# A change to a kernel

A Trainium2 kernel in Tile for eight cores. Each change is traced through the code before it is run; then its result is given, and at the end why.

## The inputs

From the reference program:

~~~python
kernel_name = 'mk_adaln_d1_jaxref_r8_0be8da'
~~~

The reference program's inputs, by name, type and shape, before any split over the cores:

~~~text
L0_attn_x: bfloat16 [8, 512, 128]
L0_attn_pre_norm_w: bfloat16 [128]
L0_attn_conv_w: bfloat16 [128, 1, 4]
L0_attn_conv_b: bfloat16 [128]
L0_attn_w_a: bfloat16 [128, 128]
L0_attn_w_i: bfloat16 [128, 128]
L0_attn_w_v: bfloat16 [128, 128]
L0_attn_out_proj_w: bfloat16 [128, 128]
L0_attn_decay_bias: bfloat16 [128]
L0_attn_ffn_norm_w: bfloat16 [128]
L0_attn_w_gate_up: bfloat16 [1024, 128]
L0_attn_w_down: bfloat16 [128, 512]
L0_ffn_gamma: bfloat16 [128]
L0_ffn_beta: bfloat16 [128]
L0_ffn_Wr: bfloat16 [128, 8]
L0_ffn_br: bfloat16 [8]
L0_ffn_W1: bfloat16 [8, 128, 512]
L0_ffn_b1: bfloat16 [8, 512]
L0_ffn_W2: bfloat16 [8, 512, 128]
L0_ffn_b2: bfloat16 [8, 128]
L0_c: bfloat16 [8, 128]
L0_wmod: bfloat16 [128, 768]
~~~

## The kernel

This version passes the check below.

~~~python
from contextlib import ExitStack
from concourse import mybir
from concourse.masks import make_identity
from concourse.replica_groups import PhysicalAddress, get_dma_mask_from_physical, logical_to_physical_core_id
F32 = mybir.dt.float32
BF = mybir.dt.bfloat16
ALU = mybir.AluOpType
ACT = mybir.ActivationFunctionType
AX = mybir.AxisListType
ET = mybir.EngineType
ALL = ("core_a", "core_b", "hbm")
LNEXP = "natural_log_exp_and_others"
def input_shard_spec():
    return {"L0_attn_x": (ALL, None, None), "L0_c": (ALL, None)}
def kernel(tc, ins, outs):
    nc = tc.nc
    pe, act, dve, pool, sp = nc.tensor, nc.scalar, nc.vector, nc.gpsimd, nc.sync
    out = outs[0]
    g = lambda k: ins[k][(slice(None),) * len(ins[k].shape)]
    with ExitStack() as es:
        sb = es.enter_context(tc.sbuf_pool(name="sb", bufs=1))
        ps = es.enter_context(tc.psum_pool(name="ps", bufs=1))
        def S(shape, dt, name):
            return sb.tile(shape, dt, name=name)
        def bank(tag, bufs, shape=(128, 512), dt=F32):
            return ps.tile(list(shape), dt, name=tag, tag=tag, bufs=bufs)
        W = lambda: bank("w", 4)
        TR = lambda: bank("tr", 1, (128, 512), BF)
        HV = lambda t_, h: t_[:, 256 * h:256 * h + 256]
        es.enter_context(tc.manual_schedule(engines={ET.PE, ET.Activation, ET.DVE, ET.Pool, ET.SP}))
        def load(t_, src, q=sp):
            q.dma_start(out=t_, in_=src)
        def col(k, q=sp):
            t_ = S([128, 1], BF, "c_" + k)
            src = g(k)
            load(t_[:], src.rearrange("a d -> d a") if len(src.shape) == 2 else src.rearrange("(d a) -> d a", a=1), q)
            return t_
        x_sb = S([128, 2, 2, 128], BF, "x_sb")
        xv = g("L0_attn_x")[0].rearrange("(h p j) d -> p h j d", p=128, j=2)
        load(x_sb[:, 0], xv[:, 0])
        load(x_sb[:, 1], xv[:, 1])
        act.preload_act_table_set(LNEXP)
        ident = S([128, 128], BF, "ident")
        make_identity(nc, ident[:])
        identf = S([128, 128], F32, "identf")
        pool.tensor_copy(identf[:], ident[:])
        wmod = S([128, 768], BF, "wmod")
        cw = S([128, 4], BF, "cw")
        wq = S([128, 3, 128], BF, "wq")
        cT = col("L0_c")
        load(wmod[:, 0:256], g("L0_wmod")[:, 0:256])
        load(wq[:, 1, :], g("L0_attn_w_a"), pool)
        load(wq[:, 0, :], g("L0_attn_w_v"))
        load(wq[:, 2, :], g("L0_attn_w_i"), pool)
        load(wmod[:, 256:768], g("L0_wmod")[:, 256:768])
        load(cw[:], g("L0_attn_conv_w").rearrange("d a k -> d (a k)"), pool)
        pnw = col("L0_attn_pre_norm_w", pool)
        cvb = col("L0_attn_conv_b")
        dcb = col("L0_attn_decay_bias")
        wo = S([128, 128], BF, "wo")
        load(wo[:], g("L0_attn_out_proj_w"))
        wgu = S([128, 2, 4, 128], BF, "wgu")
        load(wgu[:], g("L0_attn_w_gate_up").rearrange("(h p c) d -> p h c d", h=2, c=4))
        fnw = col("L0_attn_ffn_norm_w")
        wd = S([128, 128, 4], BF, "wd")
        load(wd[:], g("L0_attn_w_down").rearrange("d (p c) -> d p c", c=4))
        w1 = S([128, 8, 128, 4], BF, "w1")
        w2 = S([128, 8, 4, 128], BF, "w2")
        b1 = S([128, 8, 4], BF, "b1")
        def load_w2(lo, hi):
            load(w2[:, lo:hi], g("L0_ffn_W2")[lo:hi].rearrange("e (p c) h -> p e c h", c=4))
        def load_w1(lo, hi):
            load(w1[:, lo:hi], g("L0_ffn_W1")[lo:hi].rearrange("e d (p c) -> d e p c", c=4))
        load_w2(0, 2)
        load(b1[:], g("L0_ffn_b1").rearrange("e (p c) -> p e c", c=4))
        bet = col("L0_ffn_beta")
        load_w1(0, 4)
        load_w1(4, 8)
        load_w2(2, 4)
        load_w2(4, 8)
        gam = col("L0_ffn_gamma")
        wr = S([128, 8], BF, "wr")
        load(wr[:], g("L0_ffn_Wr"))
        b2 = S([8, 128], BF, "b2")
        load(b2[:], g("L0_ffn_b2"))
        br = S([128, 8], BF, "br")
        load(br[:], g("L0_ffn_br").rearrange("(a e) -> a e", a=1).to_broadcast([128, 8]))
        om = S([128, 128], BF, "om")
        dve.memset(om[:], 1.0 / 128)
        junk = S([128, 512], BF, "junk")
        dve.memset(junk[:], 0.0)
        eln = S([128, 1], F32, "eln")
        dve.memset(eln[:], 1e-5)
        erm = S([128, 1], F32, "erm")
        dve.memset(erm[:], 1e-6)
        hnT = S([128, 515], BF, "hnT")
        dve.memset(hnT[:, 0:3], 0.0)
        tmask = S([32, 4], F32, "tmask")
        ones1 = S([1, 128], BF, "ones1")
        dve.memset(ones1[:], 1.0)
        mhalf = S([128, 2], F32, "mhalf")
        pool.memset(mhalf[:], -0.5)
        onesc = S([128, 256], F32, "onesc")
        pool.memset(onesc[:], 1.0)
        dcb3 = S([128, 3], F32, "dcb3")
        pool.memset(dcb3[:], 0.0)
        rb1 = S([128, 8, 4], BF, "rb1")
        Cm = S([128, 128], BF, "Cm")
        pool.tensor_tensor(Cm[:], ident[:], om[:], op=ALU.subtract)
        pieces = [(0, 2), (2, 4)]
        every = [S([128, 8, 128 * (b - a)], BF, f"every{a}") for a, b in pieces]
        osb = lambda t: next(ev[:, 0, 128 * (t - a):128 * (t - a) + 128] for ev, (a, b) in zip(every, pieces) if a <= t < b)
        def warm(n, cols=256):
            t_ = bank("jk", 1)
            for _ in range(n):
                pe.matmul(t_[:, 0:cols], om[:], junk[:, 0:cols], start=True, stop=True)
        warm(12)
        xs = lambda h, j: x_sb[:, h, j, :]
        mv = S([128, 2, 2, 2], F32, "mv")
        st = S([128, 2, 2, 6], F32, "st")
        lnv = S([128, 2, 2], F32, "lnv")
        rs = S([128, 2, 2], F32, "rs")
        z = S([128, 2, 2, 128], F32, "z")
        ce_ = S([128, 1], F32, "ce_")
        sc_ = S([128, 1], BF, "sc_")
        mod = S([128, 6], F32, "mod")
        sa, ca, ga, sb_, cb, gb = [mod[:, i:i + 1] for i in range(6)]
        def stats(h):
            for j in range(2):
                dve.bn_stats(st[:, h, j, :], xs(h, j))
            for j in range(2):
                dve.bn_aggr(mv[:, h, j, :], st[:, h, j, :])
        def rstd(h):
            act.activation(lnv[:, h], mv[:, h, :, 1], ACT.Ln, bias=eln[:])
            act.activation(rs[:, h], lnv[:, h], ACT.Exp, scale=-0.5)
        hT = S([128, 512], F32, "hT")
        hb = S([128, 512], BF, "hb")
        sq = S([128, 2, 2, 128], BF, "sq")
        rr = S([128, 2, 2], F32, "rr")
        tj = lambda ap: ap.rearrange("d (p j) -> d j p", j=2)
        zps, m1 = [None, None], [None, None]
        def znorm(h, j):
            dve.tensor_scalar(z[:, h, j], xs(h, j), mv[:, h, j, 0:1], rs[:, h, j:j + 1], op0=ALU.subtract, op1=ALU.mult)
        def ztr(h):
            zps[h] = W()
            for j in range(2):
                pe.transpose(zps[h][:, j * 128:(j + 1) * 128], z[:, h, j], identf[:])
        def hmod(h):
            act.activation(sq[:, h].rearrange("d j p -> d (j p)"), zps[h][:, 0:256], ACT.Square, scale=ca, bias=sa)
            dve.tensor_scalar(tj(HV(hT, h)), zps[h][:, 0:256].rearrange("d (j p) -> d j p", j=2), ca, sa, op0=ALU.mult, op1=ALU.add)
        def rms1_stats(h):
            m1[h] = W()
            for j in range(2):
                pe.matmul(m1[h][:, j:j + 1], sq[:, h, j], om[:, 0:1], start=True, stop=True)
            act.activation(rr[:, h], m1[h][:, 0:2], ACT.Ln, bias=erm[:])
        def rms1_rows(h):
            for j in range(2):
                pe.matmul(tj(HV(m1[h], 1))[:, j], rr[:, h, j:j + 1].to_broadcast([128, 128]), identf[:], start=True, stop=True)
            dve.tensor_tensor(hnT[:, 3 + 256 * h:259 + 256 * h], HV(hT, h), HV(m1[h], 1), op=ALU.mult)
        for j in range(2):
            dve.bn_stats(st[:, 0, j, :], xs(0, j))
        for j in range(2):
            dve.bn_aggr(mv[:, 0, j, :], st[:, 0, j, :])
        act.activation(ce_[:], cT[:], ACT.Exp, scale=-1.0)
        rstd(0)
        dve.bn_stats(st[:, 1, 0, :], xs(1, 0))
        dve.bn_stats(st[:, 1, 1, :], xs(1, 1))
        dve.tensor_scalar(ce_[:], ce_[:], 1.0, None, op0=ALU.add)
        dve.bn_aggr(mv[:, 1, 0, :], st[:, 1, 0, :])
        dve.reciprocal(ce_[:], ce_[:])
        dve.bn_aggr(mv[:, 1, 1, :], st[:, 1, 1, :])
        rstd(1)
        dve.tensor_tensor(sc_[:], ce_[:], cT[:], op=ALU.mult)
        for h in range(2):
            for j in range(2):
                znorm(h, j)
        xT = S([128, 512], BF, "xT")
        xtp = ps.tile([128, 512], BF, name="xo", tag="xo", bufs=2)
        for h in range(2):
            for j in range(2):
                pe.transpose(xtp[:, 256 * h + 128 * j:256 * h + 128 * j + 128], xs(h, j), ident[:])
        mp = W()
        mpb = bank("xo", 2)
        def modcol(i, o):
            one = i in (1, 4)
            pe.matmul(o, wmod[:, 128 * i:128 * i + 128], sc_[:], start=True, stop=not one)
            if one:
                pe.matmul(o, ones1[:], ones1[:, 0:1], start=False, stop=True)
        wqp = TR()
        for j in range(3):
            pe.transpose(wqp[:, j * 128:(j + 1) * 128], wq[:, j, :], ident[:])
        for i in range(2):
            modcol(i, mp[:, i:i + 1])
        wqT = S([128, 3, 128], BF, "wqT")
        act.copy(wqT[:].rearrange("p a b -> p (a b)"), wqp[:, 0:384])
        act.copy(mod[:, 0:2], mp[:, 0:2])
        ztr(0)
        ztr(1)
        for i in range(2, 6):
            modcol(i, mpb[:, i:i + 1])
        scw = S([128, 4], F32, "scw")
        dve.tensor_tensor(scw[:], cw[:], pnw[:].to_broadcast([128, 4]), op=ALU.mult)
        wk = S([128, 4, 3, 128], BF, "wk")
        def taps(k):
            dve.tensor_scalar(wk[:, k].rearrange("p a b -> p (a b)"), wqT[:].rearrange("p a b -> p (a b)"), scw[:, k:k + 1], None, op0=ALU.mult)
        pool.tensor_copy(dcb3[:, 1:2], dcb[:])
        taps(0)
        taps(1)
        dve.tensor_copy(mod[:, 2:6], mpb[:, 2:6])
        hmod(0)
        hmod(1)
        warm(2)
        rms1_stats(0)
        bp = W()
        for j in range(3):
            pe.matmul(bp[:, j:j + 1], wqT[:, j, :], cvb[:], start=True, stop=True)
        act.activation(rr[:, 0], rr[:, 0], ACT.Exp, scale=-0.5)
        rms1_stats(1)
        act.activation(rr[:, 1], rr[:, 1], ACT.Exp, scale=-0.5)
        act.preload_act_table_set("sigmoid_and_others")
        warm(3)
        taps(2)
        taps(3)
        bias = S([128, 3], F32, "bias")
        rms1_rows(0)
        dve.tensor_tensor(bias[:], bp[:, 0:3], dcb3[:], op=ALU.add)
        warm(1)
        rms1_rows(1)
        dve.reduce_sum(tmask[:], identf[0:32, 0:32].rearrange("p (t e) -> p t e", t=4), axis=AX.X)
        act.copy(xT[:].rearrange("d (h p j) -> d h j p", h=2, j=2), xtp[:].rearrange("d (h j p) -> d h j p", h=2, j=2))
        woT = S([128, 4, 128], BF, "woT")
        sgn = S([128, 2], F32, "sgn")
        m2 = mod[:, 2:6:3]
        pool.tensor_scalar(sgn[:], m2, 0.0, 2.0, op0=ALU.is_ge, op1=ALU.mult)
        pool.tensor_scalar(sgn[:], sgn[:], -1.0, None, op0=ALU.add)
        pool.tensor_tensor(m2, m2, sgn[:], op=ALU.mult)
        pool.tensor_scalar(m2, m2, 0.25, None, op0=ALU.max)
        pool.tensor_tensor(m2, m2, sgn[:], op=ALU.mult)
        gs = S([128, 2], BF, "gs")
        pool.tensor_copy(gs[:, 0:1], gb)
        pool.tensor_tensor(gs[:, 1:2], gb, sb_, op=ALU.mult)
        sbc = S([128, 1], BF, "sbc")
        pool.tensor_copy(sbc[:], sb_)
        Mcb = S([128, 128], BF, "Mcb")
        dga = S([128, 128], BF, "dga")
        dgaC = S([128, 128], BF, "dgaC")
        dve.tensor_scalar(dgaC[:], Cm[:], ga, None, op0=ALU.mult)
        dve.tensor_scalar(Mcb[:], Cm[:], cb, None, op0=ALU.mult)
        dve.tensor_scalar(dga[:], ident[:], ga, None, op0=ALU.mult)
        gc = S([128, 1], F32, "gc")
        pool.tensor_tensor(gc[:], gb, cb, op=ALU.mult)
        fnwf = S([128, 1], F32, "fnwf")
        gamf = S([128, 1], F32, "gamf")
        betB = S([128, 128], BF, "betB")
        b1f = S([128, 8, 4], F32, "b1f")
        N0 = S([128, 128], BF, "N0")
        Ng = S([128, 128], BF, "Ng")
        wdN = S([128, 4, 128], BF, "wdN")
        csm = S([128, 1], BF, "csm")
        De = S([128, 1], F32, "De")
        csg = S([128, 1], F32, "csg")
        a = S([128, 512], F32, "a")
        ig = S([128, 512], F32, "ig")
        iv = S([128, 512], F32, "iv")
        a2 = S([128, 512], F32, "a2")
        def gate(h, j, q, c0=0):
            for k in range(4):
                pe.matmul(q[:, c0:c0 + 256], wk[:, k, j, :], hnT[:, k + 256 * h:k + 256 * h + 256], start=(k == 0), stop=(k == 3))
            return q
        qa0 = gate(0, 1, W())
        qa1 = gate(1, 1, W())
        qi0 = gate(0, 2, W())
        qi1 = gate(1, 2, W())
        gp = bank("xo", 2)
        for i in range(2):
            pe.matmul(gp[:, 128 * i:128 * i + 128], gs[:, i:i + 1].to_broadcast([128, 128]), ident[:], start=True, stop=True)
        pe.matmul(gp[:, 256:257], Cm[:], sbc[:], start=True, stop=True)
        pe.matmul(gp[:, 384:512], Cm[:], Mcb[:], start=True, stop=True)
        qv = bank("tr", 1)
        for h in range(2):
            gate(h, 0, qv, 256 * h)
        wop = bank("xo", 2)
        pe.matmul(wop[:, 0:128], wo[:], ident[:], start=True, stop=True)
        pe.matmul(wop[:, 128:256], wo[:], dgaC[:], start=True, stop=True)
        pe.matmul(wop[:, 256:384], wo[:], dga[:], start=True, stop=True)
        gpa = S([128, 257], BF, "gpa")
        gbb, sgb = gpa[:, 0:128], gpa[:, 128:256]
        csb = S([128, 1], F32, "csb")
        act.activation(HV(a, 0), qa0[:, 0:256], ACT.Sigmoid, bias=bias[:, 1:2])
        act.activation(HV(a, 1), qa1[:, 0:256], ACT.Sigmoid, bias=bias[:, 1:2])
        act.activation(HV(ig, 0), qi0[:, 0:256], ACT.Sigmoid, bias=bias[:, 2:3])
        act.activation(HV(ig, 1), qi1[:, 0:256], ACT.Sigmoid, bias=bias[:, 2:3])
        act.copy(N0[:], gp[:, 384:512])
        act.copy(gpa[:], gp[:, 0:257])
        act.preload_act_table_set("sqrt_and_others")
        ac = S([128, 512], F32, "ac")
        cd = S([128, 512], F32, "cd")
        w = S([128, 512], F32, "w_")
        s_ = S([128, 512], F32, "s_")
        rec = S([128, 512], BF, "rec")
        def decay(h):
            for n in range(4):
                if h == 0 and n % 2 == 0:
                    dve.tensor_scalar(HV(ac, n // 2), HV(a, n // 2), 1e-10, None, op0=ALU.max)
                c0 = 256 * h + 64 * n
                dve.tensor_tensor_scan(cd[:, c0:c0 + 64], ac[:, c0:c0 + 64], onesc[:, 0:64], 1e10, op0=ALU.mult, op1=ALU.mult)
        decay(0)
        decay(1)
        for h in range(2):
            pool.tensor_tensor(HV(a2, h), HV(a, h), HV(a, h), op=ALU.mult)
        pool.tensor_scalar(Ng[:], N0[:], ga, None, op0=ALU.mult)
        for h in range(2):
            pool.tensor_copy(HV(hb, h), HV(hT, h))
        pool.tensor_copy(fnwf[:], fnw[:])
        pool.tensor_copy(csb[:], gpa[:, 256:257])
        pool.tensor_scalar(csm[:], gpa[:, 256:257], 2.0 / 128, None, op0=ALU.mult)
        for h in range(2):
            dve.scalar_tensor_tensor(HV(iv, h), HV(qv, h), bias[:, 0:1], HV(ig, h), op0=ALU.add, op1=ALU.mult)
        wguT = S([128, 2, 4, 128], BF, "wguT")
        wdT = S([128, 4, 128], BF, "wdT")
        wdTc = S([128, 4, 128], BF, "wdTc")
        wgp = [ps.tile([128, 512], BF, name="w", tag="w", bufs=4), ps.tile([128, 512], BF, name="xo", tag="xo", bufs=2)]
        wdp = bank("tr", 1)
        for hf in range(2):
            for c in range(4):
                pe.transpose(wgp[hf][:, c * 128:(c + 1) * 128], wgu[:, hf, c, :], ident[:])
        pe.matmul(wop[:, 384:512], wo[:], Ng[:], start=True, stop=True)
        warm(4)
        for c in range(4):
            pe.matmul(wdp[:, c * 128:(c + 1) * 128], wd[:, :, c], dgaC[:], start=True, stop=True)
        for h in range(2):
            act.activation(HV(w, h), HV(a2, h), ACT.Sqrt, scale=-1.0, bias=1.0)
        act.copy(woT[:].rearrange("p a b -> p (a b)"), wop[:])
        def wgu_ev(h):
            act.activation(wguT[:, h].rearrange("p a b -> p (a b)"), wgp[h][:], ACT.Copy, scale=fnwf[:])
        wgu_ev(0)
        wdp3 = bank("xo", 2)
        for c in range(4):
            pe.matmul(wdp3[:, c * 128:(c + 1) * 128], wd[:, :, c], Ng[:], start=True, stop=True)
        wgu_ev(1)
        act.copy(wdN[:].rearrange("p a b -> p (a b)"), wdp3[:])
        for h in range(2):
            dve.scalar_tensor_tensor(HV(cd, h), HV(cd, h), 1.0, HV(iv, h), op0=ALU.min, op1=ALU.mult)
        for h in range(2):
            dve.scalar_tensor_tensor(HV(s_, h), HV(w, h), 1e-4, HV(cd, h), op0=ALU.max, op1=ALU.mult)
        dve.tensor_tensor_scan(HV(rec, 0), HV(ac, 0), HV(s_, 0), 0.0, op0=ALU.mult, op1=ALU.add)
        dve.tensor_tensor_scan(HV(rec, 1), HV(ac, 1), HV(s_, 1), rec[:, 255:256], op0=ALU.mult, op1=ALU.add)
        w2g = S([128, 8, 4, 128], BF, "w2g")
        def scale_w2(es):
            for e in es:
                pool.tensor_tensor(w2g[:, e], w2[:, e], gbb.unsqueeze(1).to_broadcast([128, 4, 128]), op=ALU.mult)
        scale_w2(range(1))
        pool.tensor_copy(betB[:], bet[:].to_broadcast([128, 128]))
        pool.tensor_scalar(rb1[:], b1[:], 0.0, None, op0=ALU.max)
        scale_w2(range(1, 6))
        pool.tensor_copy(gamf[:], gam[:])
        pool.tensor_tensor(csg[:], csb[:], gamf[:], op=ALU.mult)
        for ev in every:
            pool.memset(ev[:, 1:8], 0.0)
        sq2 = S([128, 512], BF, "sq2")
        hn2T = S([128, 512], BF, "hn2T")
        x1s, m2, xos = [], [], []
        def xo_pre(h):
            xo = bank("xo", 2)
            xos.append(xo)
            pe.matmul(xo[:, 0:256], dgaC[:], HV(hb, h), start=True, stop=False)
            pe.matmul(xo[:, 0:256], Cm[:], HV(xT, h), start=False, stop=False)
            pe.matmul(xo[:, 0:256], woT[:, 1], HV(rec, h), start=False, stop=False)
        gq = [None, None]
        def g_pre(h):
            q = gq[h] = W() if h else bank("jk", 1)
            pe.matmul(q[:, 0:256], Ng[:], HV(hb, h), start=True, stop=False)
            pe.matmul(q[:, 0:256], N0[:], HV(xT, h), start=False, stop=False)
            pe.matmul(q[:, 0:256], woT[:, 3], HV(rec, h), start=False, stop=False)
        tk = lambda ap, h, j: tj(HV(ap, h))[:, j, :]
        bs = [None]
        def bs_mm(h, lhs, rhs, stop=False):
            for j in range(2):
                t = 2 * h + j
                pe.matmul(bs[0][:, t * 128:(t + 1) * 128], lhs(j), rhs(j), start=False, stop=stop)
        for h in range(2):
            x1s.append(W())
            m2.append(W())
            pe.matmul(x1s[h][:, 0:256], ident[:], HV(hb, h), start=True, stop=False)
        b1ps = bank("jk", 1)
        b1v = b1ps[:, 0:32].rearrange("p (a b) -> p a b", a=8)
        pe.matmul(b1v, ident[:], b1[:], start=True, stop=False)
        def b1mm(es):
            for e in es:
                for c in range(4):
                    pe.matmul(b1v[:, e, c:c + 1], w1[:, e, :, c], bet[:], start=False, stop=False)
        b1mm(range(4))
        pe.matmul(x1s[0][:, 0:256], woT[:, 0], HV(rec, 0), start=False, stop=True)
        ces = [(e, c) for e in range(8) for c in range(4)]
        def cemm(n):
            for _ in range(n):
                e, c = ces.pop(0)
                pe.matmul(cp[:, e:e + 1], w2g[:, e, c, :], rb1[:, e, c:c + 1], start=(c == 0), stop=(c == 3))
        rt = S([128, 4], F32, "rt")
        x1c = S([128, 512], F32, "x1c")
        def rms2_stats(h):
            for c in range(2):
                k = 256 * h + 128 * c
                pe.matmul(m2[h][:, c:c + 1], sq2[:, k:k + 128], om[:, 0:1], start=True, stop=True)
            act.activation(rt[:, 2 * h:2 * h + 2], m2[h][:, 0:2], ACT.Sqrt, bias=erm[:])
        def rms2_rows(h):
            dve.reciprocal(rt[:, 2 * h:2 * h + 2], rt[:, 2 * h:2 * h + 2])
            for c in range(2):
                pe.matmul(m2[h][:, 256 + 128 * c:384 + 128 * c], rt[:, 2 * h + c:2 * h + c + 1].to_broadcast([128, 128]), identf[:], start=True, stop=True)
        def rms2_apply(h):
            dve.tensor_tensor(HV(hn2T, h), HV(x1c, h), m2[h][:, 256:512], op=ALU.mult)
        act.activation(HV(sq2, 0), x1s[0][:, 0:256], ACT.Square)
        act.copy(HV(x1c, 0), x1s[0][:, 0:256])
        rms2_stats(0)
        pe.matmul(x1s[1][:, 0:256], woT[:, 0], HV(rec, 1), start=False, stop=True)
        act.activation(HV(sq2, 1), x1s[1][:, 0:256], ACT.Square)
        dve.tensor_copy(wdTc[:].rearrange("p a b -> p (a b)"), wdp[:])
        xo_pre(0)
        rms2_rows(0)
        rms2_stats(1)
        act.copy(HV(x1c, 1), x1s[1][:, 0:256])
        act.preload_act_table_set("silu_and_others")
        rms2_rows(1)
        rms2_apply(0)
        b1mm(range(4, 8))
        pe.matmul(b1ps[:, 0:32], ones1[:], junk[0:1, 0:32], start=False, stop=True)
        act.copy(b1f[:], b1v)
        wdp2 = bank("tr", 1)
        for c in range(4):
            pe.matmul(wdp2[:, c * 128:(c + 1) * 128], wd[:, :, c], dga[:], start=True, stop=True)
        rms2_apply(1)
        dve.tensor_copy(wdT[:].rearrange("p a b -> p (a b)"), wdp2[:])
        cp = bank("tr", 1)
        pe.matmul(cp[:, 16:17], csm[:].to_broadcast([128, 128]), gpa[:, 256:257], start=True, stop=True)
        dgc = S([128, 128], BF, "dgc")
        dve.tensor_scalar(dgc[:], ident[:], gc[:], None, op0=ALU.mult)
        av = S([128, 4, 512], BF, "av")
        sq3 = S([128, 512], BF, "sq3")
        sqg = S([128, 512], BF, "sqg")
        gB = S([128, 512], BF, "gB")
        hcb = S([128, 512], BF, "hcb")
        zb = S([128, 512], BF, "zb")
        zgg = S([128, 512], F32, "zgg")
        xnT = S([128, 512], BF, "xnT")
        cmp = S([128, 2, 6, 2], F32, "cmp")
        hc, stb = xos, [None, None]
        def xo_down(h, cs):
            for c in cs:
                pe.matmul(xos[h][:, 0:256], wdTc[:, c, :], HV(av[:, c], h), start=False, stop=(c == 3))
        def g_down(h, cs):
            for c in cs:
                pe.matmul(gq[h][:, 0:256], wdN[:, c, :], HV(av[:, c], h), start=False, stop=(c == 3))
        slp = S([128, 2, 256], F32, "slp")
        def glu(h, c):
            gp = W()
            pe.matmul(gp[:, 0:256], wguT[:, 0, c, :], HV(hn2T, h), start=True, stop=True)
            pe.matmul(gp[:, 256:512], wguT[:, 1, c, :], HV(hn2T, h), start=True, stop=True)
            if (h, c) == (0, 0):
                act.activation(slp[:, 0], gp[:, 0:256], ACT.Silu)
                return gp
            sl = sb.tile([128, 256], F32, name="sl", tag="sl", bufs=4)
            act.activation(sl[:], gp[:, 0:256], ACT.Silu)
            dve.tensor_tensor(HV(av[:, c], h), sl[:], gp[:, 256:512], op=ALU.mult)
        gp0 = glu(0, 0)
        glu(0, 1)
        act.copy(slp[:, 1], gp0[:, 256:512])
        pool.tensor_tensor(HV(av[:, 0], 0), slp[:, 0], slp[:, 1], op=ALU.mult)
        glu(0, 2)
        glu(0, 3)
        glu(1, 0)
        xo_pre(1)
        g_pre(0)
        glu(1, 1)
        g_pre(1)
        glu(1, 2)
        glu(1, 3)
        scale_w2(range(6, 8))
        dve.tensor_scalar(De[:], cp[:, 16:17], 0.5, 1e-5, op0=ALU.mult, op1=ALU.add)
        def b2_sq(h):
            act.activation(HV(sq3, h), hc[h][:, 0:256], ACT.Square)
            dve.tensor_copy(HV(gB, h), gq[h][:, 0:256])
            act.activation(HV(sqg, h), gq[h][:, 0:256], ACT.Square)
        def b2_stats(h):
            stb[h] = W()
            for i, (src, v) in enumerate(((sq3, om[:, 0:1]), (gB, csm[:]), (sqg, om[:, 0:1]))):
                for c in range(2):
                    k = 256 * h + 128 * c
                    pe.matmul(stb[h][:, 2 * i + c:2 * i + c + 1], src[:, k:k + 128], v, start=True, stop=True)
        def b2_rows(h, dst, k):
            for c in range(2):
                pe.matmul(dst[:, 128 * c:128 * c + 128], cmp[:, h, k, c:c + 1].to_broadcast([128, 128]), identf[:], start=True, stop=True)
        def b2_scales(h):
            A, r3, pB, t, v, r4 = [cmp[:, h, i] for i in range(6)]
            s = stb[h]
            dve.tensor_scalar(A, s[:, 0:2], 1e-5, None, op0=ALU.add)
            pool.tensor_tensor(r3, A, mhalf[:], op=ALU.pow)
            dve.reciprocal(pB, A)
            dve.tensor_tensor(pB, pB, s[:, 4:6], op=ALU.mult)
            dve.tensor_tensor(t, r3, s[:, 2:4], op=ALU.mult)
            dve.scalar_tensor_tensor(v, t, De[:], pB, op0=ALU.add, op1=ALU.add)
            b2_rows(h, s[:, 256:512], 1)
            pool.tensor_tensor(r4, v, mhalf[:], op=ALU.pow)
            dve.scalar_tensor_tensor(HV(zgg, h), HV(gB, h), gamf[:], s[:, 256:512], op0=ALU.mult, op1=ALU.mult)
        def b2_xn(h):
            p4 = W()
            b2_rows(h, p4[:, 0:256], 5)
            dve.scalar_tensor_tensor(HV(xnT, h), HV(zgg, h), csg[:], p4[:, 0:256], op0=ALU.add, op1=ALU.mult)
        def b2_z(h):
            dve.tensor_tensor(HV(zb, h), HV(hcb, h), stb[h][:, 256:512], op=ALU.mult)
        def bs_av(h, c0, c1):
            for c in range(c0, c1):
                bs_mm(h, lambda j: tk(av[:, c], h, j), lambda j: wdT[:, c, :])
        xo_down(0, range(4))
        g_down(0, range(4))
        b2_sq(0)
        xo_down(1, range(3))
        g_down(1, range(3))
        b2_stats(0)
        b2_scales(0)
        xo_down(1, (3,))
        g_down(1, (3,))
        b2_sq(1)
        act.copy(HV(hcb, 0), hc[0][:, 0:256])
        bs[0] = bank("jk", 1)
        pe.matmul(bs[0][:].rearrange("p (a b) -> p a b", a=4), om[:], sgb.unsqueeze(1).to_broadcast([128, 4, 128]), start=True, stop=False)
        bs_mm(0, lambda j: ident[:], lambda j: xs(0, j))
        b2_stats(1)
        bs_mm(1, lambda j: ident[:], lambda j: xs(1, j))
        act.copy(HV(hcb, 1), hc[1][:, 0:256])
        act.preload_act_table_set("exp_and_others")
        bs_av(0, 0, 4)
        b2_xn(0)
        b2_scales(1)
        pe.matmul(cp[:, 48:56], betB[:], wr[:], start=True, stop=True)
        pe.matmul(cp[:, 8:16], b2[:], ident[0:8, 0:8], start=True, stop=True)
        cemm(32)
        brb = S([128, 8], F32, "brb")
        ce = S([128, 8], F32, "ce")
        cb2 = S([128, 8], F32, "cb2")
        tot = S([128, 1], F32, "tot")
        ddT = S([128, 4, 8], F32, "ddT")
        dve.tensor_tensor(brb[:], cp[:, 48:56], br[:], op=ALU.add)
        b2_z(0)
        acc = S([128, 4, 128], F32, "acc")
        dd = S([32, 128], BF, "dd")
        ddd = S([32, 4, 128], BF, "ddd")
        lg = S([128, 4, 8], F32, "lg")
        t8 = S([128, 4, 8], F32, "t8")
        G = S([128, 4, 8], F32, "G")
        mk = S([128, 4, 8], F32, "mk")
        sm = S([128, 4], F32, "sm")
        GT = S([32, 128], BF, "GT")
        bc = lambda ap: ap.to_broadcast([128, 4, 8])
        lp = cp[:, 64:96]
        def logits(h):
            for j in range(2):
                t = 2 * h + j
                pe.matmul(lp[:, t * 8:t * 8 + 8], tk(xnT, h, j), wr[:], start=True, stop=True)
        def router(k):
            if k == 0:
                dve.tensor_tensor(lg[:], lp.rearrange("p (a b) -> p a b", a=4), brb[:].unsqueeze(1).to_broadcast([128, 4, 8]), op=ALU.add)
                for t in range(4):
                    dve.max(t8[:, t], lg[:, t])
            elif k == 1:
                dve.tensor_tensor(mk[:], lg[:], bc(t8[:, :, 1:2]), op=ALU.is_ge)
                dve.tensor_tensor(lg[:], lg[:], bc(t8[:, :, 0:1]), op=ALU.subtract)
            elif k == 2:
                act.activation(G[:], lg[:], ACT.Exp)
            elif k == 3:
                dve.reduce_sum(sm[:], G[:], axis=AX.X)
                dve.reciprocal(sm[:], sm[:])
                dve.tensor_tensor(G[:], G[:], mk[:], op=ALU.mult)
                dve.tensor_tensor(G[:], G[:], bc(sm[:].unsqueeze(2)), op=ALU.mult)
        h1s = {}
        def cols(hs):
            return (0, 512) if len(hs) == 2 else (256 * hs[0], 256 * hs[0] + 256)
        def up_(e, hs, on_dve=(2,), cs=range(4)):
            lo, hi = cols(hs)
            h1 = h1s[e] if e in h1s else sb.tile([128, 4, 512], BF, name="h1", tag="h1", bufs=4)
            for c in cs:
                q = W()
                pe.matmul(q[:, 0:hi - lo], w1[:, e, :, c], xnT[:, lo:hi], start=True, stop=True)
                if c in on_dve:
                    dve.tensor_scalar(h1[:, c, lo:hi], q[:, 0:hi - lo], b1f[:, e, c:c + 1], 0.0, op0=ALU.add, op1=ALU.max)
                else:
                    act.activation(h1[:, c, lo:hi], q[:, 0:hi - lo], ACT.Relu, bias=b1f[:, e, c:c + 1])
            h1s[e] = h1
        ys = {}
        def dn(e, ts, tag=None):
            h1 = h1s[e]
            if tag:
                ys[e] = bank(tag, 2 if tag == "xo" else 1)
            y = ys[e]
            for t in ts:
                for c in range(4):
                    pe.matmul(y[:, t * 128:(t + 1) * 128], tk(h1[:, c], t // 2, t % 2), w2g[:, e, c, :],
                              start=(c == 0), stop=(c == 3))
        def gating(e, hs):
            y = ys[e]
            for h in hs:
                for j in range(2):
                    t = 2 * h + j
                    dve.scalar_tensor_tensor(osb(t) if e == 7 else acc[:, t], y[:, t * 128:(t + 1) * 128], G[:, t, e:e + 1],
                                             acc[:, t], op0=ALU.mult, op1=ALU.add)
        H0, H1, HB = (0,), (1,), (0, 1)
        def gtr():
            gtp = cp[0:32, 256:384]
            pe.transpose(gtp, G[:].rearrange("p t e -> p (t e)"), identf[:])
            act.copy(GT[:], gtp)
        A, B = (0, 1), (2, 3)
        dve.tensor_copy(ce[:], cp[:, 0:8])
        dve.scalar_tensor_tensor(cb2[:], cp[:, 8:16], gb, ce[:], op0=ALU.mult, op1=ALU.add)
        up_(0, H0, (0,), (0, 2, 3))
        b2_xn(1)
        b2_z(1)
        for h in range(2):
            bs_mm(h, lambda j: tk(hb, h, j), lambda j: dga[:])
            bs_mm(h, lambda j: tk(rec, h, j), lambda j: woT[:, 2])
        bs_av(1, 0, 4)
        for h in range(2):
            bs_mm(h, lambda j: tk(zb, h, j), lambda j: dgc[:])
        up_(0, H0, (1,), (1,))
        for _ in range(6):
            pe.matmul(cp[:, 384:512], om[:], junk[:, 0:128], start=True, stop=True)
        logits(0)
        dve.reduce_sum(tot[:], cb2[:], axis=AX.X)
        dve.tensor_scalar(ddT[:], ce[:].unsqueeze(1).to_broadcast([128, 4, 8]), -1.0, tot[:], op0=ALU.mult, op1=ALU.add)
        def up(e, cs, on_dve=()):
            up_(e, HB, on_dve, cs)
        up_(0, H1, (1,))
        logits(1)
        router(0)
        up(1, (0,))
        dn(0, (0,), "xo")
        up(1, (1,), (1,))
        dn(0, (1,))
        up(1, (2, 3))
        router(1)
        pe.transpose(cp[0:32, 128:256], ddT[:].rearrange("p t e -> p (t e)"), identf[:])
        dn(0, (2,))
        router(2)
        act.copy(dd[:], cp[0:32, 128:256])
        pool.tensor_tensor(ddd[:], dd[:].unsqueeze(1).to_broadcast([32, 4, 128]), tmask[:].unsqueeze(2).to_broadcast([32, 4, 128]), op=ALU.mult)
        up(2, (0,))
        dn(0, (3,))
        router(3)
        up(2, (1,), (1,))
        dn(1, (0,), "xo")
        up(2, (2,))
        dn(1, (1,))
        gtr()
        up(2, (3,), (3,))
        up(3, (0,))
        pe.matmul(bs[0][:], GT[:], ddd[:].rearrange("p a b -> p (a b)"), start=False, stop=True)
        act.copy(acc[:].rearrange("p a b -> p (a b)"), bs[0][:])
        todo = [(0, H0), (0, H1)]
        u_ = [(e, c) for e in range(3, 8) for c in range(4)][1:]
        d_ = [(e, t) for e in range(1, 5) for t in range(4)][2:]
        d_ += [(e, t) for h in range(2) for e in range(5, 8) for t in (2 * h, 2 * h + 1)]
        tag = iter(("jk", "xo", "xo", "tr", "jk", "xo", "xo", "tr", "jk"))
        def down_step():
            e, t = d_.pop(0)
            new = t == 0 or (e > 4 and t == 2)
            dn(e, (t,), next(tag) if new else None)
            if t == 3:
                todo.extend([(e, H1)] if e > 4 else [(e, H0), (e, H1)])
            elif e > 4 and t == 1:
                todo.append((e, H0))
        def gate_step():
            if todo:
                e, h = todo.pop(0)
                gating(e, h)
        k = 0
        while u_:
            for step in "UUDUD":
                if step == "U" and u_:
                    e, c = u_.pop(0)
                    k += 1
                    up(e, (c,), (c,) if k % 4 == 1 else ())
                    gate_step()
                elif step == "D":
                    down_step()
        while d_:
            down_step()
            gate_step()
        while todo:
            gate_step()
        with tc.collective(replica_groups=[list(range(8))], shared_outs=[ev[:, 1:8] for ev in every], sems=len(pieces)) as cc:
            for arm in tc.SwitchCoreId([ET.Pool], n=128):
                rank = arm.logical % 8
                first = arm.logical - rank
                pa = [PhysicalAddress.from_phys(logical_to_physical_core_id(first + k)) for k in range(8)]
                mask = [get_dma_mask_from_physical(pa[k].phys, pa[0].phys) if k else 0 for k in range(8)]
                for sem, ev in zip(cc.sems, every):
                    if rank:
                        cc.remote_dma(ev[:, rank], ev[:, 0], remote_sem=sem, pid=pa[0].pnc, routing_id=pa[0].rid, dma_engine_mask=mask[rank])
                    else:
                        cc.wait_entry_barrier(synchronizes=[ev[:, 1:8]])
                        cc.wait_inc(sem, sum(m.bit_count() for m in mask), acquire=[ev[:, 1:8]])
        for (a, b), ev in zip(pieces, every):
            for r0, r1 in ((0, 1), (1, 8)):
                sp.dma_start(out=out[r0:r1].rearrange("b (h p j) d -> p b h (j d)", h=2, j=2)[:, :, a // 2], in_=ev[:, r0:r1, :])
~~~

## The check

Each version is built for the chip and then run in the instruction-level simulator with its race detector on. The run must end, and the outputs must be finite and agree with the reference within bounds. A version can fail by a data race, a semaphore race, a deadlock, NaN or inf, wrong values, a read of memory that it has not written, or a refusal by the build. The simulator fills memory that was never written with NaN and refuses most reads of bytes that still belong to an earlier tile. Tile gives a tile its slot at its first write; tiles of one tag take their slots in the order in which the code first writes them, while other ready work may be reordered; a deadlock over slots is found when the kernel is built.

## Change 1, to the kernel above

~~~diff
--- before.py
+++ after.py
@@ -194,6 +194,9 @@
         wqT = S([128, 3, 128], BF, "wqT")
         act.copy(wqT[:].rearrange("p a b -> p (a b)"), wqp[:, 0:384])
         act.copy(mod[:, 0:2], mp[:, 0:2])
+        def xt_ev(h):
+            act.copy(tj(HV(xT, h)), xtp[:, 256 * h:256 * h + 256].rearrange("d (j p) -> d j p", j=2))
+        xt_ev(0)
         ztr(0)
         ztr(1)
         for i in range(2, 6):
@@ -218,16 +221,15 @@
         rms1_stats(1)
         act.activation(rr[:, 1], rr[:, 1], ACT.Exp, scale=-0.5)
         act.preload_act_table_set("sigmoid_and_others")
-        warm(3)
         taps(2)
         taps(3)
         bias = S([128, 3], F32, "bias")
         rms1_rows(0)
+        warm(2)
         dve.tensor_tensor(bias[:], bp[:, 0:3], dcb3[:], op=ALU.add)
         warm(1)
         rms1_rows(1)
         dve.reduce_sum(tmask[:], identf[0:32, 0:32].rearrange("p (t e) -> p t e", t=4), axis=AX.X)
-        act.copy(xT[:].rearrange("d (h p j) -> d h j p", h=2, j=2), xtp[:].rearrange("d (h j p) -> d h j p", h=2, j=2))
         woT = S([128, 4, 128], BF, "woT")
         sgn = S([128, 2], F32, "sgn")
         m2 = mod[:, 2:6:3]
@@ -287,6 +289,7 @@
         gbb, sgb = gpa[:, 0:128], gpa[:, 128:256]
         csb = S([128, 1], F32, "csb")
         act.activation(HV(a, 0), qa0[:, 0:256], ACT.Sigmoid, bias=bias[:, 1:2])
+        xt_ev(1)
         act.activation(HV(a, 1), qa1[:, 0:256], ACT.Sigmoid, bias=bias[:, 1:2])
         act.activation(HV(ig, 0), qi0[:, 0:256], ACT.Sigmoid, bias=bias[:, 2:3])
         act.activation(HV(ig, 1), qi1[:, 0:256], ACT.Sigmoid, bias=bias[:, 2:3])
@@ -308,14 +311,20 @@
         decay(1)
         for h in range(2):
             pool.tensor_tensor(HV(a2, h), HV(a, h), HV(a, h), op=ALU.mult)
+        pool.tensor_copy(fnwf[:], fnw[:])
         pool.tensor_scalar(Ng[:], N0[:], ga, None, op0=ALU.mult)
+        def ivm(h):
+            dve.scalar_tensor_tensor(HV(iv, h), HV(qv, h), bias[:, 0:1], HV(ig, h), op0=ALU.add, op1=ALU.mult)
+        def cdm(h, eng=dve):
+            eng.scalar_tensor_tensor(HV(cd, h), HV(cd, h), 1.0, HV(iv, h), op0=ALU.min, op1=ALU.mult)
+        ivm(0)
+        ivm(1)
+        cdm(0)
+        cdm(1, pool)
         for h in range(2):
             pool.tensor_copy(HV(hb, h), HV(hT, h))
-        pool.tensor_copy(fnwf[:], fnw[:])
         pool.tensor_copy(csb[:], gpa[:, 256:257])
         pool.tensor_scalar(csm[:], gpa[:, 256:257], 2.0 / 128, None, op0=ALU.mult)
-        for h in range(2):
-            dve.scalar_tensor_tensor(HV(iv, h), HV(qv, h), bias[:, 0:1], HV(ig, h), op0=ALU.add, op1=ALU.mult)
         wguT = S([128, 2, 4, 128], BF, "wguT")
         wdT = S([128, 4, 128], BF, "wdT")
         wdTc = S([128, 4, 128], BF, "wdTc")
@@ -337,14 +346,9 @@
         wdp3 = bank("xo", 2)
         for c in range(4):
             pe.matmul(wdp3[:, c * 128:(c + 1) * 128], wd[:, :, c], Ng[:], start=True, stop=True)
-        wgu_ev(1)
-        act.copy(wdN[:].rearrange("p a b -> p (a b)"), wdp3[:])
-        for h in range(2):
-            dve.scalar_tensor_tensor(HV(cd, h), HV(cd, h), 1.0, HV(iv, h), op0=ALU.min, op1=ALU.mult)
         for h in range(2):
             dve.scalar_tensor_tensor(HV(s_, h), HV(w, h), 1e-4, HV(cd, h), op0=ALU.max, op1=ALU.mult)
-        dve.tensor_tensor_scan(HV(rec, 0), HV(ac, 0), HV(s_, 0), 0.0, op0=ALU.mult, op1=ALU.add)
-        dve.tensor_tensor_scan(HV(rec, 1), HV(ac, 1), HV(s_, 1), rec[:, 255:256], op0=ALU.mult, op1=ALU.add)
+            dve.tensor_tensor_scan(HV(rec, h), HV(ac, h), HV(s_, h), rec[:, 255:256] if h else 0.0, op0=ALU.mult, op1=ALU.add)
         w2g = S([128, 8, 4, 128], BF, "w2g")
         def scale_w2(es):
             for e in es:
@@ -402,9 +406,7 @@
             for c in range(2):
                 k = 256 * h + 128 * c
                 pe.matmul(m2[h][:, c:c + 1], sq2[:, k:k + 128], om[:, 0:1], start=True, stop=True)
-            act.activation(rt[:, 2 * h:2 * h + 2], m2[h][:, 0:2], ACT.Sqrt, bias=erm[:])
         def rms2_rows(h):
-            dve.reciprocal(rt[:, 2 * h:2 * h + 2], rt[:, 2 * h:2 * h + 2])
             for c in range(2):
                 pe.matmul(m2[h][:, 256 + 128 * c:384 + 128 * c], rt[:, 2 * h + c:2 * h + c + 1].to_broadcast([128, 128]), identf[:], start=True, stop=True)
         def rms2_apply(h):
@@ -412,26 +414,27 @@
         act.activation(HV(sq2, 0), x1s[0][:, 0:256], ACT.Square)
         act.copy(HV(x1c, 0), x1s[0][:, 0:256])
         rms2_stats(0)
+        act.activation(rt[:, 0:2], m2[0][:, 0:2], ACT.Sqrt, bias=erm[:])
         pe.matmul(x1s[1][:, 0:256], woT[:, 0], HV(rec, 1), start=False, stop=True)
         act.activation(HV(sq2, 1), x1s[1][:, 0:256], ACT.Square)
-        dve.tensor_copy(wdTc[:].rearrange("p a b -> p (a b)"), wdp[:])
-        xo_pre(0)
+        act.preload_act_table_set("silu_and_others")
+        dve.reciprocal(rt[:, 0:2], rt[:, 0:2])
         rms2_rows(0)
         rms2_stats(1)
-        act.copy(HV(x1c, 1), x1s[1][:, 0:256])
-        act.preload_act_table_set("silu_and_others")
+        dve.tensor_scalar(rt[:, 2:4], m2[1][:, 0:2], 1e-6, None, op0=ALU.add)
+        pool.tensor_tensor(rt[:, 2:4], rt[:, 2:4], mhalf[:], op=ALU.pow)
+        dve.tensor_copy(HV(x1c, 1), x1s[1][:, 0:256])
+        dve.tensor_scalar(wguT[:, 1].rearrange("p a b -> p (a b)"), wgp[1][:], fnwf[:], None, op0=ALU.mult)
+        rms2_apply(0)
         rms2_rows(1)
-        rms2_apply(0)
-        b1mm(range(4, 8))
-        pe.matmul(b1ps[:, 0:32], ones1[:], junk[0:1, 0:32], start=False, stop=True)
-        act.copy(b1f[:], b1v)
-        wdp2 = bank("tr", 1)
-        for c in range(4):
-            pe.matmul(wdp2[:, c * 128:(c + 1) * 128], wd[:, :, c], dga[:], start=True, stop=True)
-        rms2_apply(1)
-        dve.tensor_copy(wdT[:].rearrange("p a b -> p (a b)"), wdp2[:])
-        cp = bank("tr", 1)
-        pe.matmul(cp[:, 16:17], csm[:].to_broadcast([128, 128]), gpa[:, 256:257], start=True, stop=True)
+        dve.tensor_copy(wdTc[:].rearrange("p a b -> p (a b)"), wdp[:])
+        def late_weights():
+            b1mm(range(4, 8))
+            pe.matmul(b1ps[:, 0:32], ones1[:], junk[0:1, 0:32], start=False, stop=True)
+            wdp2 = bank("tr", 1)
+            for c in range(4):
+                pe.matmul(wdp2[:, c * 128:(c + 1) * 128], wd[:, :, c], dga[:], start=True, stop=True)
+            return wdp2
         dgc = S([128, 128], BF, "dgc")
         dve.tensor_scalar(dgc[:], ident[:], gc[:], None, op0=ALU.mult)
         av = S([128, 4, 512], BF, "av")
@@ -466,16 +469,20 @@
         act.copy(slp[:, 1], gp0[:, 256:512])
         pool.tensor_tensor(HV(av[:, 0], 0), slp[:, 0], slp[:, 1], op=ALU.mult)
         glu(0, 2)
+        rms2_apply(1)
         glu(0, 3)
         glu(1, 0)
+        xo_pre(0)
+        glu(1, 1)
+        wdp2 = late_weights()
+        act.copy(b1f[:], b1v)
+        dve.tensor_copy(wdN[:].rearrange("p a b -> p (a b)"), wdp3[:])
+        g_pre(0)
+        glu(1, 2)
+        g_pre(1)
+        glu(1, 3)
         xo_pre(1)
-        g_pre(0)
-        glu(1, 1)
-        g_pre(1)
-        glu(1, 2)
-        glu(1, 3)
         scale_w2(range(6, 8))
-        dve.tensor_scalar(De[:], cp[:, 16:17], 0.5, 1e-5, op0=ALU.mult, op1=ALU.add)
         def b2_sq(h):
             act.activation(HV(sq3, h), hc[h][:, 0:256], ACT.Square)
             dve.tensor_copy(HV(gB, h), gq[h][:, 0:256])
@@ -513,6 +520,10 @@
         xo_down(0, range(4))
         g_down(0, range(4))
         b2_sq(0)
+        act.copy(wdT[:].rearrange("p a b -> p (a b)"), wdp2[:])
+        cp = bank("tr", 1)
+        pe.matmul(cp[:, 16:17], csm[:].to_broadcast([128, 128]), gpa[:, 256:257], start=True, stop=True)
+        dve.tensor_scalar(De[:], cp[:, 16:17], 0.5, 1e-5, op0=ALU.mult, op1=ALU.add)
         xo_down(1, range(3))
         g_down(1, range(3))
         b2_stats(0)
~~~

### Trace

1. Hunks in order, without judgement.
 - H1: new `xt_ev(h)` on ACT; `xt_ev(0)` reads half of `xtp` (tag xo) into `xT`.
 - H2: `warm(3)` goes, `warm(2)` comes after `rms1_rows(0)` (tag jk); the whole-`xT` copy goes.
 - H3: `xt_ev(1)` follows the first Sigmoid.
 - H4: `fnwf` copy is earlier on Pool; `ivm`, `cdm` are moved earlier, `cdm(1, pool)` on Pool.
 - H5: `wgu_ev(1)` and the ACT `wdN` copy go; `s_` and `rec` alternate by half.
 - H6/H7: the Sqrt and reciprocal leave the helpers. Half 1 uses add on DVE and pow on Pool; `x1c` half 1 and `wguT[:, 1]` move to DVE; `late_weights` is defined; the early `xo_pre(0)`, `b1f`, `wdp2`, `wdT`, `cp` go.
 - H8: `rms2_apply(1)`, both `xo_pre`, `late_weights`, `b1f`, `wdN` and both `g_pre` are placed among the `glu` calls.
 - H9: `wdT` copy on ACT, then `cp` and `De`, after `b2_sq(0)`.

2. Does `xt_ev` write the same bytes? The old copy mapped `(h j p)` columns of `xtp` to `(h p j)` columns of `xT`. The new one takes columns 256h to 256h+255 as `(j p)` and writes `tj(HV(xT, h))`, which is `d j p` of a `(p j)` range. For h=1, j=1, p=5, source column 389 goes to 256+11=267 in both forms. The two calls cover all 512 columns before `g_pre` and `xo_pre` read them.

3. Does the later `xt_ev(1)` block a slot? Tag xo has two slots, first written as `xtp`, `mpb`, `gp`, `wop`, `wgp[1]`, `wdp3`, `xos[0]`, `xos[1]`. `gp` can have a slot when `mpb` goes (`dve.tensor_copy(mod[:, 2:6], ...)`), and `wop` after `xtp` goes. `xt_ev(1)` waits on ACT behind the Sigmoid of `qa0`, and PE issues `qa0` ahead of `gp`. The Sigmoid also needs `bias`, a DVE add of `bp`, again earlier on PE. There is no loop.

4. Warm tiles: each writes jk from `om` and `junk`, both set long before, and nothing reads the result. The next jk user is `b1ps`, after the last warm. H2 closes.

5. H4 on Pool: is `eng.scalar_tensor_tensor` fed legal memory? The operands are `cd` and `iv`, both `S([128, 512], F32, ...)`, so SBUF. The Trainium skill says GpSimd cannot touch PSUM; `qv`, the PSUM operand, stays on DVE in `ivm`. The scalar is the immediate 1.0, output fp32. Whether the Pool builder takes this two-op form is not stated by the Trainium skill; for its own compute calls the printed kernel uses only `tensor_scalar`, `tensor_tensor`, copies and memsets there. The open point stays as residual risk.

6. Does Pool wait on something behind it? `cdm(1, pool)` waits for `decay(1)` and `ivm(1)`. `ivm(1)` needs `qv`, written on PE after `gp`, and the ACT Sigmoid of `ig`. PE's `wop` matmul with `Ng` uses a Pool result issued before `cdm`; `fnwf` too is ahead of it. `hb`, `csb`, `csm` behind it are first used later, by `x1s`, `csg` and `cp`. Pool halves and DVE halves of `cd` are disjoint, and Tile tracks the read by the `s_` op.

7. H5: first trip writes `s_` columns 0–255 from `w`, `cd`, then `rec` 0–255 with start 0.0; second trip scans from `rec[:, 255:256]`, written by the trip before. Same arithmetic as before.

8. RMS of half 0: ACT Sqrt into `rt[:, 0:2]`, DVE reciprocal, then `rms2_rows(0)`. Half 1: `m2[1][:, 0:2]` + 1e-6, then pow with `mhalf`, [128, 2] of -0.5: the value is (m+eps)^-0.5, what Sqrt and reciprocal gave. Does any Sqrt follow the moved preload? The one RMS Sqrt left sits before `act.preload_act_table_set("silu_and_others")`, and those for `w` are earlier still; after it, up to the next preload, come copies, Silu and Square. Pool reaches the pow after `scale_w2(range(1, 6))` and memsets, which depend on loads and `gpa` only.

9. Who writes `wguT[:, 1]`? The DVE `tensor_scalar` from `wgp[1][:]` with `fnwf`, fp32 [128, 1], ahead of `glu(0, 0)`. PSUM is the only tensor input, legal for DVE. `x1c` half 1 is copied by DVE while ACT squares the same bank `x1s[1]`; the skill's collision rule counts reads against reads, but Tile serialises two engines on one bank of a tensor.

10. Tag w, four slots. At `rms2_stats(1)` the four slots are those of `x1s[0]`, `x1s[1]`, `m2[0]`, `m2[1]`; the fourth was `wgp[0]`'s, freed by `wgu_ev(0)`. `glu(0,0)` takes what the ACT readers of `x1s[0]` free; `glu(0,1)` that of `x1s[1]`, freed by Square and the DVE copy; `glu(0,2)` that of `m2[0]`, freed by `rms2_apply(0)`, ahead on DVE. `rms2_apply(1)` stands behind the DVE multiply of `glu(0,2)`, but `glu(0,2)` needs nothing from it. `glu(0,3)` gets `gp0`'s or `glu(0,1)`'s slot. `glu(1,0)` reads `hn2T` half 1 after that apply.

11. Tags xo and jk in H8. `xo_pre(0)` needs `wgp[1]` released: DVE, step 9. `xo_pre(1)` needs `wdp3` released: the `wdN` copy on DVE, issued after `glu(1,1)` and before `g_pre(0)`. `g_pre(0)` takes jk after `b1ps`, whose last reader is `act.copy(b1f[:], b1v)`; that waits on `late_weights`, earlier on PE. `g_pre(1)` holds a w slot until `b2_sq(1)`; with `glu(1,3)`, `stb[0]` and one more, four suffice. `stb[1]` comes after `b2_sq(1)` in the code.

12. Tag tr: `wdp` is released by the DVE `wdTc` copy, before the first `glu`; `wdp2` is then written in `late_weights`; `act.copy(wdT...)` after `b2_sq(0)` releases it for `cp`. PE reaches `cp` after `g_down(0)`, on which `b2_sq(0)` depends, so PE waits on ACT and ACT on earlier PE. `De` precedes `b2_scales(0)` on DVE; `wdT` precedes `bs_av`; the first other use of `cp` (columns 48–55) is later.

13. Names: `hc` is the list `xos` itself, so `hc[0]` is there once `xo_pre(0)` has appended; order 0 then 1 holds. `cemm` looks up `cp` when called, after its assignment. `wdN` is written before `g_down`. The `b1ps` group keeps one opening matmul with `start=True`, and only it uses that bank until closed, so no bits are cleared between.

14. Weighing: no cycle, stale read or value change was found. The riskiest new access is the Pool write of `cd` half 1, closed by operands in SBUF and by Tile's dependency to `HV(s_, 1)`; acceptance of the op on Pool is the one point left uncertain. The forecast is a pass, with a build refusal as the chief alternative.

Verdict before the run: it passes the check (chance of passing: 77 in 100).

### Result

The version was refused by the build.

~~~text
ValueError: I-405: Engine Pool is invalid for TensorScalarPtr instruction. Must be DVE. A scalar_tensor_tensor runs only on the Vector engine (DVE), and the compiler refuses the program. Use nc.vector.scalar_tensor_tensor
~~~

## Trying a fix

Error I-405 says that a `scalar_tensor_tensor` was issued on Pool and that only DVE takes it. The change gave `cdm` an `eng` argument and calls `cdm(1, pool)`, so `eng.scalar_tensor_tensor` for half 1 of `cd` goes to Pool. Step 5 checked the operands' memory and left the engine open. No other printed line issues this instruction on Pool: the remaining calls all name `dve`. The repair must supply min(cd, 1.0) times `iv` for columns 256 to 511 before the `s_` op reads them. Moving the call back to DVE would also cure it, but would drop the split of the work. A Pool `tensor_scalar` with `ALU.min`, followed by a Pool `tensor_tensor` with `ALU.mult`, keeps the split and uses instruction kinds that the passing kernel already issues on Pool.

~~~diff
--- before.py
+++ after.py
@@ -316,10 +316,11 @@
         def ivm(h):
             dve.scalar_tensor_tensor(HV(iv, h), HV(qv, h), bias[:, 0:1], HV(ig, h), op0=ALU.add, op1=ALU.mult)
-        def cdm(h, eng=dve):
-            eng.scalar_tensor_tensor(HV(cd, h), HV(cd, h), 1.0, HV(iv, h), op0=ALU.min, op1=ALU.mult)
+        def cdm(h):
+            dve.scalar_tensor_tensor(HV(cd, h), HV(cd, h), 1.0, HV(iv, h), op0=ALU.min, op1=ALU.mult)
         ivm(0)
         ivm(1)
         cdm(0)
-        cdm(1, pool)
+        pool.tensor_scalar(HV(cd, 1), HV(cd, 1), 1.0, None, op0=ALU.min)
+        pool.tensor_tensor(HV(cd, 1), HV(cd, 1), HV(iv, 1), op=ALU.mult)
         for h in range(2):
             pool.tensor_copy(HV(hb, h), HV(hT, h))
~~~

Both new Pool instructions have printed precedents and work on fp32 data in SBUF. Clamping in place and then multiplying gives the fused op's values, and Tile orders the pair and the later `s_` read. No tile is added, so space and slots stay as they were. The refusal came at build, so a slot deadlock or a race elsewhere in the large reordering could still show. A recount of tags w, xo, tr and jk found none; a pass is likely. Chance of passing: 86 in 100.

The patched version passed the check.

The run confirms that the build accepts the Pool pair and that the whole reordered kernel passes the check; the patched version was not run on a chip. The patch cures the fault and keeps half 1 of `cd` on Pool, at the price of two Pool instructions where the change had one. Issuing half 1 on `dve` is another place to mend, which no run tried. The other hunks passed together; none was tested alone.

## Why change 1 failed

The rule that decides the case comes from the message: the instruction kind is tied to the Vector engine. It does not depend on the operands, so SBUF, fp32 and an immediate scalar do not help. `cdm(0)` keeps the default `dve` and is legal. Before the change, a loop issued this operation for both halves as `dve.scalar_tensor_tensor`, which kept the lines within the rule.

On a chip. The build refuses this version, so no program exists and nothing reaches a chip.

The trace in hindsight. Step 5 reached the exact line and asked whether `eng.scalar_tensor_tensor` is fed legal memory on Pool. It then observed that for its own compute calls the printed kernel uses "only `tensor_scalar`, `tensor_tensor`, copies and memsets there", and left the point as residual risk. Step 14 named acceptance of the op on Pool "the one point left uncertain" and a build refusal the chief alternative, so the risk was seen; what proved wrong is the forecast of a pass.

The printed code pointed the other way: every other `scalar_tensor_tensor` is written `dve.`, and no Pool use exists. That is strong evidence, though not the rule itself, which the message states. An instruction kind new to an engine deserved more weight against a pass.

Step 11 also says, without a full count, that four w slots suffice with `glu(1,3)` and `stb[0]`; the patched version keeps that order and passed. Step 6's ordering of Pool work held as well: the patched version has its two Pool instructions at the place of the refused one.

To carry over. When a change moves an operation to another engine, check that the engine accepts that instruction kind, apart from whether its operands are legal there. A scalar_tensor_tensor is refused on GpSimd, by the build's message.
